# A change to a kernel

A Trainium2 kernel in raw Bass. Each change is traced through the code before it is run; then its result is given, and at the end why.

## The inputs

From the reference program:

~~~python
kernel_name = 'mk_xattn_seq_d1_seqx_r4_dbc7b7'
~~~

The reference program's inputs, by name, type and shape:

~~~text
x: float32 [16, 128, 320]
ctx_2048: float32 [16, 128, 512]
L0_xattn_to_q_w: float32 [320, 320]
L0_xattn_to_k_w: float32 [512, 320]
L0_xattn_to_v_w: float32 [512, 320]
L0_xattn_to_k_object_w: float32 [512, 320]
L0_xattn_to_v_object_w: float32 [512, 320]
L0_xattn_to_k_others_w: float32 [512, 320]
L0_xattn_to_v_others_w: float32 [512, 320]
L0_xattn_to_k_ip_w: float32 [512, 320]
L0_xattn_to_v_ip_w: float32 [512, 320]
L0_xattn_to_out_w: float32 [320, 320]
L0_xattn_to_out_b: float32 [320]
~~~

## The kernel

This version passes the check below. Parts that the changes do not touch are left out, as marked.

~~~python
from contextlib import ExitStack
import numpy as np
import concourse.bass as bass
from concourse import mybir
F32 = mybir.dt.float32
F32R = mybir.dt.float32r
BF16 = mybir.dt.bfloat16
ALU = mybir.AluOpType
ACT = mybir.ActivationFunctionType
AX_X = mybir.AxisListType.X
B, S, C, CA = 16, 128, 320, 512
H, HD = 20, 16
G = 4
N_TXT, N_OBJ, N_OTH = 77, 4, 4
N_IP = S - N_TXT - N_OBJ - N_OTH
N_BIG = N_TXT + N_IP
N_SML = N_OBJ
PAIRS = B // 2
T2 = 2 * S
SCALE = 1.0 / float(np.sqrt(HD))
KC = CA // 128
XC = [128, 128, C - 256]
HT = 4
NT = H // HT
SLOTS_Q = [0, 0, 0, 1, 1, 2]
SLOTS_K = [0, 1, 2, 0, 1, 0]
KS = 16 * len(SLOTS_Q)
# ... lines 28 to 33 stand in the diff
class Pair:
    def __init__(self, index, parity, use):
        self.i, self.par, self.use = index, parity, use
def pair(i):
    return Pair(i, i % 2, i // 2)
def build(nc, xT, xn, cM, cS, wq, wkt, wvt, wki, wvi, wko, wvo, wkh, wvh, wo, bo, ident_d, krow_d, ind_d, out):
    ctx = ExitStack()
    with ctx:
        def sb(name, shape, dt=F32):
            return ctx.enter_context(nc.sbuf_tensor(name, shape, dt))
        def ps(name, shape):
# ... lines 45 to 78 stand in the diff
        vip = sb("vip", [2 * N_IP, C])
        vsm_then_os = sb("vsm_then_os", [128, 2 * C])
        vsm = vsm_then_os[0:B * N_SML, :].rearrange("p (g n) -> p g n", g=2)
        vs_dram = nc.dram_tensor("vs_dram", (PAIRS, 2, 2 * N_SML, C), F32, kind="Internal").ap()
        nm = sb("nm", [128, H, G])
        nmr = sb("nmr", [128, 2, G, HH])
        mp = sb("mp", [128, 2, 3, G, HH], BF16)
        mT = sb("mT", [MR, 2, 128], BF16)
        pT = wks_then_pT[:, :].rearrange("p (t j s) -> p t j s", t=NT, j=HT)
# ... lines 88 to 98 stand in the diff
        ps_p = [ps(f"ps_p{k}", [128, 512]) for k in range(2)]
        w_ks, w_vs, w_q, w_k, w_v, w_o = (sem(n) for n in ("w_ks", "w_vs", "w_q", "w_k", "w_v", "w_o"))
        consts, zeros, spread_in, krow_in = sem("consts"), sem("zeros"), sem("spread_in"), sem("krow_in")
        w_hi, w_lo, x_hi, x_lo, c_hi, c_lo = (sem(n) for n in ("w_hi", "w_lo", "x_hi", "x_lo", "c_hi", "c_lo"))
        x_in = [sem(f"x_in{p}") for p in range(2)]
        c_in = [sem(f"c_in{p}") for p in range(2)]
        xn_in = [sem(f"xn_in{b}") for b in range(2)]
        casts = sem("casts")
        q_done, k_done, v_done = sem("q_done"), sem("k_done"), sem("v_done")
        q_hi, k_hi, q_rest, k_rest = sem("q_hi"), sem("k_hi"), sem("q_rest"), sem("k_rest")
        q_mid, k_mid, k_small = sem("q_mid"), sem("k_mid"), sem("k_small")
        q_parts, k_parts = sem("q_parts"), sem("k_parts")
        q_st = [sem(f"q_st{p}") for p in range(2)]
        k_st = [sem(f"k_st{p}") for p in range(2)]
        v_put, vip_out = sem("v_put"), sem("vip_out")
        v_in = [sem(f"v_in{p}") for p in range(2)]
        s_done, s_max, m_chain, m_parts = sem("s_done"), sem("s_max"), sem("m_chain"), sem("m_parts")
# ... lines 116 to 121 stand in the diff
        sm_k, sm_v, sm_hi, sm_rest, sm_mid, sm_parts, sm_vout, sm_dram = (
            sem(n) for n in ("sm_k", "sm_v", "sm_hi", "sm_rest", "sm_mid", "sm_parts", "sm_vout", "sm_dram"))
        block = ctx.enter_context(nc.Block())
        @block.sync
        def _(sp):
            xn_v = xn.rearrange("(p b q) n -> p b q n", b=2, q=S)
            out_v = out.rearrange("(p b q) n -> p b q n", b=2, q=S)
            def addresses(i, *tensors):
                if not isinstance(i, int):
# ... lines 131 to 138 stand in the diff
            def load_next(q):
                addresses(q.i, xT, cM)
                sp.wait_ge(v_done, 3 * (q.i - 1))
                load_tokens(q.i, q.par)
            def stack(q, parts, slots, to, part_done, done):
                for c in range(2):
                    for part in range(3):
                        sp.wait_ge(part_done[part], 2 * q.i + 1 + c)
                        for n in [n for n in range(len(slots)) if slots[n] == part]:
                            rows = slice(16 * n, 16 * n + 16)
                            if c == 0:
                                sp.dma_start(to[q.par][rows, 0:16, :], parts[:, part, 0:2, :]).then_inc(done[q.par], 16)
                            else:
                                sp.dma_start(to[q.par][rows, 16:H, :], parts[0:XC[2], part, 2, :]).then_inc(done[q.par], 16)
# ... lines 153 to 173 left out
            def step(q, a, first=False):
# ... lines 175 to 186 left out
                if q is not None:
                    if not (isinstance(q.i, int) and q.i < 2):
                        sp.wait_ge(pv_done, 2 * NT * (q.i - 1))
                    spread_v(q)
# ... lines 191 to 198 stand in the diff
            sp.dma_start(cT_sb[:, 0, :, :], cM[0].rearrange("(k p) t -> p k t", p=128)).then_inc(c_in[0], 16)
            for g, wk in enumerate((wkt, wki)):
                sp.dma_start(wk_sb[g][:, :, :], wk.rearrange("(k p) n -> p k n", p=128)).then_inc(w_k, 16)
            for g, wv in enumerate((wvo, wvh)):
                sp.dma_start(wvs_sb[:, g, :, :], wv.rearrange("(k p) n -> p k n", p=128)).then_inc(w_vs, 16)
# ... lines 204 to 209 stand in the diff
            sp.dma_start(bias[:, :], bo.partition_broadcast(128)).then_inc(consts, 16)
            stack_k(pair(0))
# ... lines 212 to 219 stand in the diff
                             .to_broadcast([MS, H, T2])).then_inc(krow_in, 16)
            sp.wait_ge(sm_vout, 2)
            for g in range(2):
                sp.dma_start(vs_dram.rearrange("p b r n -> (p b) r n")[:, g * N_SML:(g + 1) * N_SML, :],
                             vsm[:, g, :]).then_inc(sm_dram, 16)
            sp.wait_ge(sm_dram, 32)
# ... lines 226 to 231 stand in the diff
            with sp.Fori(0, (PAIRS - 4) // 2) as j:
                load_next(Pair(4 + 2 * j, 0, 2 + j))
# ... lines 234 to 236 left out
            step(pair(PAIRS - 1), PAIRS - 2)
            step(None, PAIRS - 1)
            store(PAIRS - 1, 1)
            for b in range(2):
# ... lines 241 to 264 stand in the diff
                for c in range(2):
                    mm = q_chunk(q, ps_p[0][:, c * T2:(c + 1) * T2], c)
                mm.then_inc(q_done, 1)
            def project_q2(q):
                if not (isinstance(q.i, int) and q.i == 0):
                    pe.wait_ge(k_rest, 2 * q.i + 2)
                q_chunk(q, ps_p[1][0:XC[2], 0:T2], 2).then_inc(q_done, 1)
            def k_chunk(q, bank, at, c):
                w = XC[c]
                view = ps_p[bank][0:w, at:at + T2].rearrange("p (b t) -> p b t", b=2)
                for g, (t0, n) in enumerate(((0, N_TXT), (N_TXT, N_IP))):
                    rhs = cT_sb[:, q.par, :, 2 * t0:2 * (t0 + n)].rearrange("p k (b t) -> p k b t", b=2)
                    for k in range(KC):
                        mm = nc.tensor.matmul(view[:, :, t0:t0 + n], wk_sb[g][:, k, c * 128:c * 128 + w],
                                              rhs[:, k, :, :], start=(k == 0), stop=(k == KC - 1))
                return mm
            def project_k01(q, c):
# ... lines 282 to 288 left out
                else:
                    k_chunk(q, 0, T2, 1).then_inc(k_done, 1)
# ... lines 291 to 296 left out
            def project_v(q, n):
# ... lines 298 to 301 left out
                else:
                    pe.wait_ge(v_put, 2 * q.i + 1)
# ... lines 304 to 316 stand in the diff
                if t >= 2:
                    pe.wait_ge(s_max, NT * n + t - 1)
# ... lines 319 to 323 left out
                for j in range(HT):
                    h = t * HT + j
                    mm = nc.tensor.matmul(ps_s[t % 2][:, j, :], qst[a.par][0:KS, h, b * S:(b + 1) * S],
                                          kst[a.par][0:KS, h, b * S:(b + 1) * S], start=True, stop=True)
                mm.then_inc(s_done, 1)
            def turn_maxima(a, b):
                n = 2 * a.i + b
                pe.wait_ge(m_parts, n + 1)
                for half in range(2):
                    mm = nc.tensor.matmul(ps_s[1][0:MR, half, :], mp[:, half, :, :, :].rearrange("p a g h -> p (a g h)"),
                                          identb[:, :], start=True, stop=True)
                mm.then_inc(mt_done, 1)
            def exp_tile(a, b, t, fresh, last=False):
                n = 2 * a.i + b
                bank = t_bank(b, 1 + t)
                if last and t < 2:
                    pe.wait_ge(t_exp, NT * n + t - 1)
                    if b == 0 and t == 0:
                        pe.wait_ge(res_done, n - 1)
                elif t >= 2:
# ... lines 344 to 350 stand in the diff
                    pe.wait_ge(m_st, 16 * (n + 1))
                for j in range(HT):
                    h = t * HT + j
                    mm = nc.tensor.matmul(ps_t[bank][:, j, :], kst[a.par][:, h, b * S:(b + 1) * S],
                                          qst[a.par][:, h, b * S:(b + 1) * S], start=True, stop=True)
                mm.then_inc(t_done, 1)
            def value_tile(a, b, t, fresh):
                n = 2 * a.i + b
                bank = (n0(b) + t) % 2
                if not (fresh and t < 2):
                    pe.wait_ge(o_norm, NT * n + t - 1)
                if t == 0:
                    pe.wait_ge(v_put, 2 * (a.i + 1))
                    pe.wait_ge(v_in[a.par], N_VDMA * (a.use + 1))
                pe.wait_ge(t_exp, NT * n + t + 1)
                for j in range(HT):
                    h = t * HT + j
                    mm = nc.tensor.matmul(ps_o[bank][:, j * OW:(j + 1) * OW], pT[:, t, j, :],
                                          vbd[:, a.par, b, :, h * HD:(h + 1) * HD], start=True, stop=True)
                mm.then_inc(pv_done, 1)
            def turn_heads(n, b, last=False):
# ... lines 372 to 378 stand in the diff
                    bank = ps_t[t_bank(b, 0)][:, :, :].rearrange("p j t -> p (j t)")
# ... lines 380 to 402 stand in the diff
                if nxt is not None:
                    if nb == 0:
                        pe.wait_ge(q_st[nxt.par], RELAY * (nxt.use + 1))
                        pe.wait_ge(k_st[nxt.par], RELAY * (nxt.use + 1))
                    score_tile(nxt, nb, 0, False)
                    score_tile(nxt, nb, 1, False)
                for t in range(NT):
                    value_tile(a, b, t, fresh)
                    if t + 2 < NT:
                        exp_tile(a, b, t + 2, fresh)
# ... lines 413 to 423 stand in the diff
                    pe.wait_ge(k_st[0], RELAY)
                    for t in range(2):
# ... lines 426 to 436 left out
                if first:
                    pe.wait_ge(casts, 3)
                    turn_maxima(a, 0)
                    pe.wait_ge(w_lo, 4)
                    project_q01(q)
                    project_q2(q)
                    pe.wait_ge(krow_in, 32)
                    for t in range(2):
# ... lines 445 to 451 stand in the diff
                    if q is not None:
                        project_q01(q)
                    exp_tile(a, 0, 1, False)
                    if q is not None:
# ... lines 456 to 471 left out
            for g in range(2):
                for c in range(3):
# ... lines 474 to 476 left out
                    for k in range(KC):
                        mm = nc.tensor.matmul(view[:, :, g * N_SML:(g + 1) * N_SML],
# ... lines 479 to 486 left out
            for g in range(2):
                for k in range(KC):
                    mm = nc.tensor.matmul(ps_o[g][0:B * N_SML, 0:C], cS_sb[:, k, g * B * N_SML:(g + 1) * B * N_SML],
                                          wvs_sb[:, g, k, :], start=(k == 0), stop=(k == KC - 1))
                mm.then_inc(sm_v, 1)
# ... lines 492 to 501 left out
            turn_heads(n, 0, last=True)
            for t in range(2):
                exp_tile(a, 0, t, False, last=True)
                score_tile(a, 1, 3 + t, False)
# ... lines 506 to 517 stand in the diff
                        exp_tile(a, 1, t, False, last=True)
            turn_heads(B, 0, last=True)
            output(B, 0, last=True)
        @block.scalar
        def _(act):
            def q_high(q, c):
                act.wait_ge(q_done, 2 * q.i + 1 + c)
                if c == 0:
                    if not (isinstance(q.i, int) and q.i == 0):
                        act.wait_ge(q_st[1 - q.par], RELAY * (q.use + q.par))
                    nc.scalar.activation(qp[:, 0, 0:2, :].rearrange("p c t -> p (c t)"), ps_p[0][:, :],
                                         ACT.Copy).then_inc(q_hi, 1)
                else:
                    nc.scalar.activation(qp[0:XC[2], 0, 2, :], ps_p[1][0:XC[2], 0:T2], ACT.Copy).then_inc(q_hi, 1)
            def k_high(q, c):
                act.wait_ge(k_done, 2 * q.i + 1 + c)
                if c == 0:
# ... lines 535 to 537 left out
                    dst = kp[:, 0, 0:2, :, :].rearrange("p c b t -> p (c b) t")
# ... lines 539 to 545 left out
            def q_middle(q, c):
                act.wait_ge(q_rest, 2 * q.i + 1 + c)
                rows, cs = (128, slice(0, 2)) if c == 0 else (XC[2], slice(2, 3))
                nc.scalar.activation(qp[0:rows, 1, cs, :], qr[0:rows, cs, :], ACT.Copy).then_inc(q_mid, 1)
            def k_middle(q, c):
                act.wait_ge(k_rest, 2 * q.i + 1 + c)
                rows, cs = (128, slice(0, 2)) if c == 0 else (XC[2], slice(2, 3))
                nc.scalar.activation(kp[0:rows, 1, cs, :, 0:N_BIG].rearrange("p c b t -> p (c b) t"),
                                     kr[0:rows, cs, :, :].rearrange("p c b t -> p (c b) t"), ACT.Copy).then_inc(k_mid, 1)
            def v_text(q, b):
                act.wait_ge(v_done, 3 * q.i + 1 + b)
                nc.scalar.activation(vbd[0:N_TXT, q.par, b, 0, :], ps_p[b][0:N_TXT, 0:C], ACT.Copy).then_inc(v_put, 1)
            def v_image(q):
                act.wait_ge(v_done, 3 * q.i + 3)
                if not (isinstance(q.i, int) and q.i == 0):
                    act.wait_ge(v_in[1 - q.par], N_VDMA * (q.use + q.par))
                nc.scalar.activation(vip[:, :], ps_p[0][0:2 * N_IP, 0:C], ACT.Copy).then_inc(vip_out, 1)
# ... lines 563 to 571 stand in the diff
                if not (first_pair(a) and b == 0):
                    act.wait_ge(m_st, 16 * n)
                nc.scalar.activation(mT[:, :, :], ps_s[1][0:MR, 0:2, :], ACT.Copy).then_inc(mt_out, 1)
# ... lines 575 to 577 left out
            def exponentials(a, b, t, fresh):
                n = 2 * a.i + b
                bank = t_bank(b, 1 + t)
                act.wait_ge(t_done, NT * n + t + 1)
                if not fresh:
                    act.wait_ge(pv_done, NT * (n - 1) + t + 1)
# ... lines 584 to 593 stand in the diff
                nc.scalar.activation(cT_h[0][:, :, :], cT_sb[:, q.par, :, :], ACT.Copy).then_inc(c_hi, 1)
# ... lines 595 to 637 left out
            q_high(pair(0), 0)
# ... lines 639 to 646 stand in the diff
                                 ACT.Copy).then_inc(sm_hi, 1)
# ... lines 648 to 651 left out
            k_middle(pair(0), 1)
# ... lines 653 to 658 stand in the diff
            act.wait_ge(zeros, 1)
# ... lines 660 to 665 left out
            with act.Fori(0, (PAIRS - 2) // 2) as j:
                step(Pair(2 + 2 * j, 0, 1 + j), Pair(1 + 2 * j, 1, j))
                step(Pair(3 + 2 * j, 1, 1 + j), Pair(2 + 2 * j, 0, 1 + j))
            a = pair(PAIRS - 1)
# ... lines 670 to 676 stand in the diff
                    exponentials(a, b, t, False)
            heads_out(B, 0, last=True)
        @block.vector
        def _(dve):
            def q_low(q, c):
# ... lines 682 to 684 left out
                if c == 0:
                    nc.vector.tensor_tensor(qr[:, 0:2, :].rearrange("p c t -> p (c t)"), ps_p[0][:, :],
                                            qp[:, 0, 0:2, :].rearrange("p c t -> p (c t)"), ALU.subtract).then_inc(q_rest, 1)
                else:
                    nc.vector.tensor_tensor(qr[0:XC[2], 2, :], ps_p[1][0:XC[2], 0:T2], qp[0:XC[2], 0, 2, :],
                                            ALU.subtract).then_inc(q_rest, 1)
            def k_low(q, c):
# ... lines 692 to 694 left out
                if c == 0:
                    src = ps_p[0][:, :].rearrange("p (m t) -> p m t", t=S)
                    hi = kp[:, 0, 0:2, :, :].rearrange("p c b t -> p (c b) t")
                    dst = kr[:, 0:2, :, :].rearrange("p c b t -> p (c b) t")
# ... lines 699 to 715 left out
            def split_maxima(a, b, link):
# ... lines 717 to 727 left out
                else:
                    dve.wait_ge(m_chain, 3 * n + 3)
                    nc.vector.tensor_tensor(mp[:, :, 2, :, :], nmr[:, :, :, :], mp[:, :, 1, :, :], ALU.subtract).then_inc(m_parts, 1)
            def heads_of(bank):
                return ps_o[bank][:, 0:HT * OW].rearrange("p (j w) -> p j w", w=OW)
            def invert(a, b, t):
                n = 2 * a.i + b
                bank = (n0(b) + t) % 2
                dve.wait_ge(pv_done, NT * n + t + 1)
                nc.vector.reciprocal(rz[:, bank, :, :], heads_of(bank)[:, :, G * HD:G * HD + G]).then_inc(z_inv, 1)
            def normalise(a, b, t, fresh):
                n = 2 * a.i + b
                bank = (n0(b) + t) % 2
                if t == 0 and not fresh and not (first_pair(a) and b == 1):
                    dve.wait_ge(o_sum, n - 1)
                dve.wait_ge(z_inv, NT * n + t + 1)
                nc.vector.tensor_tensor(og[:, b, t * HT:(t + 1) * HT, :, :].rearrange("p j g d -> p (j g) d"),
# ... lines 745 to 750 stand in the diff
                flat = ps_p[1][:, :] if last else ps_t[t_bank(b, NT + 1)][:, :, :].rearrange("p j t -> p (j t)")
                nc.vector.tensor_tensor(res[:, 1 - b, :], flat[:, 0:C], xb[:, 1 - b, :], ALU.add).then_inc(res_done, 1)
            def attend(a, b, fresh, nxt, nb, low=None):
                if nxt is not None:
# ... lines 755 to 772 left out
                if not fresh:
# ... lines 774 to 776 left out
                        dve.wait_ge(stored[1], 16 * (a.i - 1))
                    result(2 * a.i + b, b)
            def step(q, a, first=False):
                if q is not None:
                    if first:
                        for t in range(NT):
                            maxima(a, 0, t, True)
                            maxima_small(t)
                        for link in range(4):
# ... lines 786 to 793 stand in the diff
            for c in range(2):
                q_low(pair(0), c)
            dve.wait_ge(sm_hi, 1)
            nc.vector.tensor_tensor(ksr.rearrange("p c b r -> p (c b r)"), small_k[:, 0:384],
                                    ksm[:, 0, :, :, :].rearrange("p c b r -> p (c b r)"), ALU.subtract).then_inc(sm_rest, 1)
            dve.wait_ge(sm_rest, 1)
            nc.vector.tensor_copy(ksm[:, 1, :, :, :], ksr).then_inc(sm_mid, 1)
            dve.wait_ge(sm_mid, 1)
            nc.vector.tensor_tensor(ksm[:, 2, :, :, :], ksr, ksm[:, 1, :, :, :], ALU.subtract).then_inc(sm_parts, 1)
# ... lines 803 to 812 stand in the diff
            dve.wait_ge(consts, 48)
            nc.vector.tensor_copy(identb[:, :], ident[:, :]).then_inc(casts, 1)
            nc.vector.tensor_copy(krow[:, :], krow_f[:, :]).then_inc(casts, 1)
            step(pair(1), pair(0), first=True)
            step(pair(2), pair(1))
            step(pair(3), pair(2))
            with dve.Fori(0, (PAIRS - 4) // 2) as j:
                step(Pair(4 + 2 * j, 0, 2 + j), Pair(3 + 2 * j, 1, 1 + j))
                step(Pair(5 + 2 * j, 1, 2 + j), Pair(4 + 2 * j, 0, 2 + j))
            a = pair(PAIRS - 1)
# ... lines 823 to 828 stand in the diff
                        split_maxima(a, 1, 0)
# ... lines 830 to 832 left out
                        split_maxima(a, 1, 2)
# ... lines 834 to 841 stand in the diff
        def _(pool):
            def sum_groups(n, b):
                pool.wait_ge(o_norm, NT * (n + 1))
                g_v = og[:, b, :, :, :].rearrange("p h (x y) d -> p h x (y d)", x=2)
                s_v = os[:, :, :, :].rearrange("p h y d -> p h (y d)")
                nc.gpsimd.tensor_tensor(s_v, g_v[:, :, 0, :], g_v[:, :, 1, :], ALU.add).then_inc(o_half, 1)
                pool.wait_ge(o_half, n + 1)
                nc.gpsimd.tensor_tensor(on[:, b, :].rearrange("p (h d) -> p h d", d=HD), os[:, :, 0, :], os[:, :, 1, :],
                                        ALU.add).then_inc(o_sum, 1)
            def add_bias(a, b):
                pool.wait_ge(xn_in[b], 16 * (a + 1))
                nc.gpsimd.tensor_tensor(xb[:, b, :], xn_sb[:, b, :], bias[:, :], ALU.add).then_inc(xb_done, 1)
            def q_split(q, c):
                rows, cs = (128, slice(0, 2)) if c == 0 else (XC[2], slice(2, 3))
                pool.wait_ge(q_mid, 2 * q.i + 1 + c)
                nc.gpsimd.tensor_tensor(qp[0:rows, 2, cs, :], qr[0:rows, cs, :], qp[0:rows, 1, cs, :],
                                        ALU.subtract).then_inc(q_parts, 1)
            def k_split(q):
                for c in range(2):
                    rows, cs = (128, slice(0, 2)) if c == 0 else (XC[2], slice(2, 3))
                    def view(x):
                        return x.rearrange("p c b t -> p (c b) t")
                    rest = view(kr[0:rows, cs, :, :])
                    mid = view(kp[0:rows, 1, cs, :, 0:N_BIG])
# ... lines 866 to 876 stand in the diff
                                        ALU.subtract).then_inc(c_lo, 1)
# ... lines 878 to 912 left out
def t_bank(b, position):
    return (b * (NT + 2) + position) % 2
# ... lines 915 to 920 left out
def kernel(**inputs):
    import concourse.bacc as _bacc
    from concourse.bass_utils import run_bass_kernel_spmd as _run
    x = np.asarray(inputs["x"])
    ctx = np.asarray(inputs["ctx_2048"])
    w = {k: np.asarray(v) for k, v in inputs.items() if k.startswith("L0_xattn_")}
# ... lines 927 to 933 stand in the diff
    cM = np.ascontiguousarray(np.concatenate(big, axis=1).transpose(0, 2, 1))
    cS = np.ascontiguousarray(np.concatenate([grp[g].reshape(-1, CA) for g in (1, 2)], axis=0).T)
    group_of = np.repeat(np.arange(G), [N_TXT, N_IP, N_OBJ, N_OTH])
    krow = np.zeros((3, G, 2, S), np.float32)
    ind = np.zeros((S, H, HD), np.float32)
    for g in range(G):
        krow[:, g, :, group_of == g] = 1.0
# ... lines 941 to 952 stand in the diff
    args = []
    for name, a in arrays.items():
        args.append(nc.dram_tensor("in_" + name, a.shape, F32, kind="ExternalInput").ap())
    out = nc.dram_tensor("out_0", (B * S, C), F32, kind="ExternalOutput").ap()
# ... lines 957 to 959 left out
~~~

## The check

Each version is built for the chip and then run in the instruction-level simulator with its race detector on. The run must end, and the outputs must be finite and agree with the reference within bounds. A version can fail by a data race, a semaphore race, a deadlock, NaN or inf, wrong values, a read of memory that it has not written, or a refusal by the build. The simulator fills memory that was never written with NaN and refuses most reads of bytes that still belong to an earlier tile. The race detector takes semaphore waits and drains, with what follows from them, as order. Queue order serves between TensorE's matmuls and transposes, except in the row-tile case below; on another engine it does not order a compute instruction's write after an earlier compute instruction's read, whatever the distance. It also counts as data races, when nothing orders them, two engines on one PSUM bank and 32-partition quadrant, reads included; two matmuls from different row tiles of one tiling mode into one bank and quadrant; and two Pool instructions in which different Q7 cores both read or both write the same 16 partitions, the cores being counted from each operand's start partition. A wait on an engine's compute instruction covers its earlier compute instructions. Most reads of SBUF or PSUM bytes last written under another tensor's name are refused, padding included.

## Change 1, to the kernel above

~~~diff
--- before.py
+++ after.py
@@ -28,6 +28,7 @@
 HH = H // 2
 MS = 3 * G
 MR = MS * HH
+TERMS_C = [(128, k, i, j) for k in range(2) for i, j in ((0, 0), (0, 1), (1, 0))] + [(128, 2, 0, 0), (XC[2], 2, 1, 0)]
 OW = (G + 1) * HD
 RELAY = 12 * 16
 N_VDMA = 4 * 16
@@ -45,34 +46,40 @@
             return ctx.enter_context(nc.psum_tensor(name, shape, F32))
         def sem(name):
             return ctx.enter_context(nc.semaphore(name))
-        wq_sb = sb("wq_sb", [128, 3, C])
-        wo_sb = sb("wo_sb", [128, 3, C])
+        wq_then_on = sb("wq_then_on", [128, 3 * C])
+        wo_then_res = sb("wo_then_res", [128, 3 * C])
+        wq_sb = wq_then_on[:, :].rearrange("p (k n) -> p k n", k=3)
+        wo_sb = wo_then_res[:, :].rearrange("p (k n) -> p k n", k=3)
         wk_sb = [sb(f"wk_sb{g}", [128, KC, C]) for g in range(2)]
         wv_sb = [sb(f"wv_sb{g}", [128, KC, C]) for g in range(2)]
         wks_then_pT = sb("wks_then_pT", [128, 2 * KC * C])
         wvs_then_og = sb("wvs_then_og", [128, 2 * KC * C])
         wks_sb = wks_then_pT[:, :].rearrange("p (g k n) -> p g k n", g=2, k=KC)
         wvs_sb = wvs_then_og[:, :].rearrange("p (g k n) -> p g k n", g=2, k=KC)
+        wv_then_xn = wv_sb[0]
+        xn_sb = wv_then_xn[:, 0:2, :]
         bias = sb("bias", [128, C])
         ident = sb("ident", [128, 128])
         identb = sb("identb", [128, 128], BF16)
         krow_f = sb("krow_f", [MS, T2])
         krow = sb("krow", [MS, T2], BF16)
         wq_h = [sb(f"wq_h{k}", [128, 3, C], F32R) for k in range(2)]
+        wo_h = [sb(f"wo_h{k}", [128, 3, C], F32R) for k in range(2)]
         wv_h = [[sb(f"wv_h{g}{k}", [128, KC, C], F32R) for k in range(2)] for g in range(2)]
         xT_sb = sb("xT_sb", [128, 2, 3, T2])
         cT_sb = sb("cT_sb", [128, 2, KC, 2 * N_BIG])
-        xT_h = [sb(f"xT_h{k}", [128, 3, T2], F32R) for k in range(2)]
+        xT_h = [sb(f"xT_h{k}", [128, 3 - k, T2], F32R) for k in range(2)]
         cT_h = [sb(f"cT_h{k}", [128, KC, 2 * N_BIG], F32R) for k in range(2)]
         cS_then_xb = sb("cS_then_xb", [128, 2 * C])
         cS_sb = cS_then_xb[:, 0:2 * KC * B * N_SML].rearrange("p (k r) -> p k r", k=KC)
-        xn_sb = sb("xn_sb", [128, 2, C])
         xb = cS_then_xb[:, :].rearrange("p (b n) -> p b n", b=2)
         qp = sb("qp", [128, 3, 3, T2], BF16)
         kp = sb("kp", [128, 3, 3, 2, S], BF16)
         ksm = sb("ksm", [128, 3, 3, B, 2 * N_SML], BF16)
         qr = sb("qr", [128, 3, T2])
-        kr = sb("kr", [128, 3, 2, N_BIG])
+        kr_all = sb("kr", [128, 3 * 2 * N_BIG])
+        kr = kr_all[:, :].rearrange("p (c b t) -> p c b t", c=3, b=2)
+        ksr = kr_all[:, 0:3 * B * 2 * N_SML].rearrange("p (c b r) -> p c b r", c=3, b=B)
         qst = [sb(f"qst{p}", [KS + MS, H, T2], BF16) for p in range(2)]
         kst = [sb(f"kst{p}", [KS + MS, H, T2], BF16) for p in range(2)]
         vbd = sb("vbd", [128, 2, 2, G + 1, C])
@@ -88,11 +95,9 @@
         rz = sb("rz", [128, 2, HT, G])
         og = wvs_then_og[:, :].rearrange("p (b h g d) -> p b h g d", b=2, h=H, g=G)
         os = vsm_then_os[:, :].rearrange("p (h y d) -> p h y d", h=H, y=2)
-        on = sb("on", [128, 2, H * HD])
-        ksr_then_oT = sb("ksr_then_oT", [128, 2 * 3 * 128])
-        ksr = ksr_then_oT[:, 0:3 * 2 * B * N_SML].rearrange("p (c b r) -> p c b r", c=3, b=B)
-        oT = ksr_then_oT[:, :].rearrange("p (b c q) -> p b c q", b=2, c=3)
-        res = sb("res", [128, 2, C])
+        on = wq_then_on[:, 0:2 * H * HD].rearrange("p (b n) -> p b n", b=2)
+        oT = [sb(f"oT{k}", [128, 2, 3 - k, 128], F32R) for k in range(2)]
+        res = wo_then_res[:, 0:2 * C].rearrange("p (b n) -> p b n", b=2)
         ps_s = [ps(f"ps_s{k}", [128, HT, S]) for k in range(2)]
         ps_t = [ps(f"ps_t{k}", [128, HT, S]) for k in range(2)]
         ps_o = [ps(f"ps_o{k}", [128, 512]) for k in range(2)]
@@ -116,6 +121,7 @@
         mt_done, mt_out, m_st = sem("mt_done"), sem("mt_out"), sem("m_st")
         t_done, t_exp, pv_done = sem("t_done"), sem("t_exp"), sem("pv_done")
         z_inv, o_norm, o_half, o_sum = sem("z_inv"), sem("o_norm"), sem("o_half"), sem("o_sum")
+        ot_low = sem("ot_low")
         ot_done, ot_out, out_done, xb_done, res_done = (
             sem(n) for n in ("ot_done", "ot_out", "out_done", "xb_done", "res_done"))
         stored = [sem(f"stored{b}") for b in range(2)]
@@ -131,8 +137,7 @@
                     for t in tensors:
                         sp.snap(i * (t.size() // t.shape[0]) * 4)
             def load_x_turned(i, p):
-                sp.dma_start(xT_sb[:, p, 0:2, :], xT[i, 0:256, :].rearrange("(k p) t -> p k t", p=128)).then_inc(x_in[p], 16)
-                sp.dma_start(xT_sb[0:XC[2], p, 2, :], xT[i, 256:C, :]).then_inc(x_in[p], 16)
+                sp.dma_start(xT_sb[:, p, :, :], xT[i].rearrange("(k p) t -> p k t", p=128)).then_inc(x_in[p], 16)
             def load_tokens(i, p):
                 load_x_turned(i, p)
                 sp.dma_start(cT_sb[:, p, :, :], cM[i].rearrange("(k p) t -> p k t", p=128)).then_inc(c_in[p], 16)
@@ -191,8 +196,7 @@
                 if a is not None:
                     store(a, 0)
             load_x_turned(0, 0)
-            sp.dma_start(wq_sb[:, 0:2, :], wq[0:256, :].rearrange("(k p) n -> p k n", p=128)).then_inc(w_q, 16)
-            sp.dma_start(wq_sb[0:XC[2], 2, :], wq[256:C, :]).then_inc(w_q, 16)
+            sp.dma_start(wq_sb[:, :, :], wq.rearrange("(k p) n -> p k n", p=128)).then_inc(w_q, 16)
             sp.dma_start(cS_sb[:, :, :], cS.rearrange("(k p) t -> p k t", p=128)).then_inc(w_ks, 16)
             for g, wk in enumerate((wko, wkh)):
                 sp.dma_start(wks_sb[:, g, :, :], wk.rearrange("(k p) n -> p k n", p=128)).then_inc(w_ks, 16)
@@ -204,6 +208,7 @@
             for g, wv in enumerate((wvt, wvi)):
                 sp.dma_start(wv_sb[g][:, :, :], wv.rearrange("(k p) n -> p k n", p=128)).then_inc(w_v, 16)
             load_tokens(1, 1)
+            sp.dma_start(wo_sb[:, :, :], wo.rearrange("(k p) n -> p k n", p=128)).then_inc(w_o, 16)
             stack_q(pair(0))
             sp.dma_start(ident[:, :], ident_d).then_inc(consts, 16)
             sp.dma_start(krow_f[:, :], krow_d).then_inc(consts, 16)
@@ -212,8 +217,6 @@
             for p in range(2):
                 for b in range(2):
                     sp.dma_start(vbd[:, p, b, G, :], ind_d).then_inc(spread_in, 16)
-            sp.dma_start(wo_sb[:, 0:2, :], wo[0:256, :].rearrange("(k p) n -> p k n", p=128)).then_inc(w_o, 16)
-            sp.dma_start(wo_sb[0:XC[2], 2, :], wo[256:C, :]).then_inc(w_o, 16)
             sp.wait_ge(casts, 3)
             for p in range(2):
                 sp.dma_start(kst[p][KS:KS + MS, :, :], krow[:, :].rearrange("r (o t) -> r o t", o=1)
@@ -226,6 +229,7 @@
             sp.wait_ge(zeros, 1)
             spread_v(pair(0))
             load_next(pair(2))
+            sp.wait_ge(w_lo, 4)
             step(pair(1), 0, first=True)
             load_next(pair(3))
             step(pair(2), 1)
@@ -241,24 +245,19 @@
                 sp.wait_ge(stored[b], 16 * PAIRS)
         @block.tensor
         def _(pe):
-            def passes(q, plain, halves, m):
+            def q_chunk(q, to, c):
+                cols = slice(c * 128, c * 128 + XC[c])
                 if isinstance(q.i, int) and q.i == 0:
-                    return [plain]
-                (s, t) = halves
-                return [(s[0], t[0]), (s[0], t[1]), (s[1], t[0])]
-            def q_chunk(q, to, c):
-                w, pairs = XC[c], passes(q, (wq_sb, xT_sb[:, q.par, :, :]), (wq_h, [x[:, :, :] for x in xT_h]), None)
-                n = 0
-                for wt, xt in pairs:
-                    for k in range(3):
-                        mm = nc.tensor.matmul(to, wt[0:XC[k], k, c * 128:c * 128 + w], xt[0:XC[k], k, :],
-                                              start=(n == 0), stop=(n == 3 * len(pairs) - 1))
-                        n += 1
+                    terms = [(wq_sb[0:XC[k], k, cols], xT_sb[0:XC[k], q.par, k, :]) for k in range(3)]
+                else:
+                    terms = [(wq_h[i][0:rows, k, cols], xT_h[j][0:rows, k, :]) for rows, k, i, j in TERMS_C]
+                for n, (w, x) in enumerate(terms):
+                    mm = nc.tensor.matmul(to, w, x, start=(n == 0), stop=(n == len(terms) - 1))
                 return mm
             def project_q01(q):
                 if isinstance(q.i, int) and q.i == 0:
-                    pe.wait_ge(w_q, 32)
-                    pe.wait_ge(x_in[0], 32)
+                    pe.wait_ge(w_q, 16)
+                    pe.wait_ge(x_in[0], 16)
                 else:
                     pe.wait_ge(k_rest, 2 * q.i + 1)
                     pe.wait_ge(x_lo, 2 * q.i)
@@ -304,13 +303,13 @@
                 if n == 0 and not (isinstance(q.i, int) and q.i == 0):
                     pe.wait_ge(c_lo, q.i)
                 t0, m = [(0, N_TXT), (N_TXT, N_TXT), (2 * N_TXT, 2 * N_IP)][n]
-                pairs = passes(q, (cT_sb[:, q.par, :, :], wv_sb[n // 2]), ([c[:, :, :] for c in cT_h], wv_h[n // 2]), m)
-                left = KC * len(pairs)
-                for ct, wt in pairs:
-                    for k in range(KC):
-                        mm = nc.tensor.matmul(ps_p[n % 2][0:m, 0:C], ct[:, k, t0:t0 + m], wt[:, k, :],
-                                              start=(left == KC * len(pairs)), stop=(left == 1))
-                        left -= 1
+                if isinstance(q.i, int) and q.i == 0:
+                    terms = [(cT_sb[:, 0, k, t0:t0 + m], wv_sb[n // 2][:, k, :]) for k in range(KC)]
+                else:
+                    terms = [(cT_h[i][:, k, t0:t0 + m], wv_h[n // 2][j][:, k, :])
+                             for k in range(KC) for i, j in ((0, 0), (0, 1), (1, 0))]
+                for i, (ct, wv) in enumerate(terms):
+                    mm = nc.tensor.matmul(ps_p[n % 2][0:m, 0:C], ct, wv, start=(i == 0), stop=(i == len(terms) - 1))
                 mm.then_inc(v_done, 1)
             def score_tile(a, b, t, fresh):
                 n = 2 * a.i + b
@@ -344,7 +343,7 @@
                     pe.wait_ge(t_exp, NT * n + t - 1)
                 elif not fresh:
                     if t == 1:
-                        pe.wait_ge(ot_out, n)
+                        pe.wait_ge(ot_low, n)
                     elif not (first_pair(a) and b == 1):
                         pe.wait_ge(res_done, n - 1)
                 if t == 0:
@@ -372,7 +371,7 @@
                 if last:
                     bank = ps_p[0][:, :]
                     if b == 1 or n == B:
-                        pe.wait_ge(ot_out, n - 1)
+                        pe.wait_ge(ot_low, n - 1)
                     else:
                         pe.wait_ge(vip_out, PAIRS)
                 else:
@@ -380,23 +379,25 @@
                     pe.wait_ge(t_exp, NT * n)
                 pe.wait_ge(o_sum, n)
                 for c in range(3):
-                    mm = nc.tensor.transpose(bank[0:XC[c], c * 128:(c + 1) * 128],
-                                             on[:, 1 - b, c * 128:c * 128 + XC[c]], ident[:, :])
+                    heads = on[:, 1 - b, c * 128:c * 128 + XC[c]]
+                    if c == 2:
+                        heads = heads.rearrange("p (o d) -> p o d", o=1).to_broadcast([128, 2, XC[2]])
+                    mm = nc.tensor.transpose(bank[:, c * 128:(c + 1) * 128], heads, ident[:, :])
                 mm.then_inc(ot_done, 1)
-            def output(n, b, last=False, chunks=range(3)):
+            def output(n, b, last=False, part=TERMS_C):
                 bank = ps_p[1][:, :] if last else ps_t[t_bank(b, NT + 1)][:, :, :].rearrange("p j t -> p (j t)")
-                if 0 in chunks:
+                if part[0] == TERMS_C[0]:
                     if not last:
                         pe.wait_ge(t_exp, NT * n + NT - 1)
                     elif b == 1 or n == B:
                         pe.wait_ge(res_done, n - 1)
                     else:
                         pe.wait_ge(v_put, 2 * PAIRS)
-                    pe.wait_ge(ot_out, n)
-                for c in chunks:
-                    mm = nc.tensor.matmul(bank[:, 0:C], oT[0:XC[c], 1 - b, c, :], wo_sb[0:XC[c], c, :],
-                                          start=(c == 0), stop=(c == 2))
-                if 2 in chunks:
+                    pe.wait_ge(ot_low, n)
+                for rows, k, i, j in part:
+                    mm = nc.tensor.matmul(bank[:, 0:C], oT[j][0:rows, 1 - b, k, :], wo_h[i][0:rows, k, :],
+                                          start=((rows, k, i, j) == TERMS_C[0]), stop=((rows, k, i, j) == TERMS_C[-1]))
+                if part[-1] == TERMS_C[-1]:
                     mm.then_inc(out_done, 1)
             def attend(a, b, fresh, nxt, nb):
                 n = 2 * a.i + b
@@ -413,11 +414,11 @@
                         if nxt is not None:
                             score_tile(nxt, nb, t + 2, False)
                 if not fresh:
-                    output(n, b, chunks=range(2))
+                    output(n, b, part=TERMS_C[:6])
                 if nxt is not None:
                     turn_maxima(nxt, nb)
                 if not fresh:
-                    output(n, b, chunks=range(2, 3))
+                    output(n, b, part=TERMS_C[6:])
             def step(q, a, first=False):
                 if first:
                     pe.wait_ge(q_st[0], RELAY)
@@ -445,7 +446,6 @@
                         exp_tile(a, 0, t, True)
                     pe.wait_ge(spread_in, 64)
                     pe.wait_ge(consts, 48)
-                    pe.wait_ge(w_o, 32)
                 else:
                     turn_heads(2 * a.i, 0)
                     exp_tile(a, 0, 0, False)
@@ -506,12 +506,12 @@
             for b in range(2):
                 for t in range(NT):
                     value_tile(a, b, t, False)
-                    if t == 1 and b == 0:
-                        turn_maxima(a, 1)
                     if t == 1 and b == 1:
                         turn_heads(n + 1, 1, last=True)
                     if t + 2 < NT:
                         exp_tile(a, b, t + 2, False)
+                    if t == 1 and b == 0:
+                        turn_maxima(a, 1)
                 output(n + b, b, last=True)
                 if b == 0:
                     for t in range(2):
@@ -563,9 +563,8 @@
             def heads_out(n, b, last=False):
                 act.wait_ge(ot_done, n)
                 flat = ps_p[0][:, :] if last else ps_t[t_bank(b, 0)][:, :, :].rearrange("p j t -> p (j t)")
-                dst = oT[:, 1 - b, :, :].rearrange("p c t -> p (c t)")
-                nc.scalar.activation(dst[:, 0:256], flat[:, 0:256], ACT.Copy)
-                nc.scalar.activation(dst[0:XC[2], 256:384], flat[0:XC[2], 256:384], ACT.Copy).then_inc(ot_out, 1)
+                dst = oT[0][:, 1 - b, :, :].rearrange("p c t -> p (c t)")
+                nc.scalar.activation(dst, flat[:, 0:384], ACT.Copy).then_inc(ot_out, 1)
             def maxima_out(a, b):
                 n = 2 * a.i + b
                 act.wait_ge(mt_done, n + 1)
@@ -584,10 +583,9 @@
                 nc.scalar.activation(pT[:, t, :, :], ps_t[bank][:, :, :], ACT.Exp, scale=SCALE)\
                   .then_inc(t_exp, 1)
             def high_halves(q):
-                act.wait_ge(x_in[q.par], 32 * (q.use + 1))
+                act.wait_ge(x_in[q.par], 16 * (q.use + 1))
                 act.wait_ge(q_done, 2 * q.i)
-                nc.scalar.activation(xT_h[0][:, 0:2, :], xT_sb[:, q.par, 0:2, :], ACT.Copy).then_inc(x_hi, 1)
-                nc.scalar.activation(xT_h[0][0:XC[2], 2, :], xT_sb[0:XC[2], q.par, 2, :], ACT.Copy).then_inc(x_hi, 1)
+                nc.scalar.activation(xT_h[0][:, :, :], xT_sb[:, q.par, :, :], ACT.Copy).then_inc(x_hi, 1)
             def high_context(q):
                 act.wait_ge(c_in[q.par], 16 * (q.use + 1))
                 act.wait_ge(v_done, 3 * q.i)
@@ -639,8 +637,7 @@
             q_middle(pair(0), 0)
             q_high(pair(0), 1)
             q_middle(pair(0), 1)
-            nc.scalar.activation(wq_h[0][:, 0:2, :], wq_sb[:, 0:2, :], ACT.Copy).then_inc(w_hi, 1)
-            nc.scalar.activation(wq_h[0][0:XC[2], 2, :], wq_sb[0:XC[2], 2, :], ACT.Copy).then_inc(w_hi, 1)
+            nc.scalar.activation(wq_h[0][:, :, :], wq_sb[:, :, :], ACT.Copy).then_inc(w_hi, 1)
             act.wait_ge(sm_k, 1)
             small_k = ps_s[0][:, :, :].rearrange("p j t -> p (j t)")
             nc.scalar.activation(ksm[:, 0, :, :, :].rearrange("p c b r -> p (c b r)"), small_k[:, 0:384],
@@ -653,6 +650,8 @@
             act.wait_ge(w_v, 32)
             for g in range(2):
                 nc.scalar.activation(wv_h[g][0][:, :, :], wv_sb[g][:, :, :], ACT.Copy).then_inc(w_hi, 1)
+            act.wait_ge(w_o, 16)
+            nc.scalar.activation(wo_h[0][:, :, :], wo_sb[:, :, :], ACT.Copy).then_inc(w_hi, 1)
             for g in range(2):
                 act.wait_ge(sm_v, g + 1)
                 nc.scalar.activation(vsm[:, g, :], ps_o[g][0:B * N_SML, 0:C], ACT.Copy).then_inc(sm_vout, 1)
@@ -670,7 +669,7 @@
             heads_out(B - 2, 0, last=True)
             for b in range(2):
                 for t in range(NT):
-                    if t == 3 and b == 0:
+                    if t == 4 and b == 0:
                         maxima_out(a, 1)
                     if t == 3 and b == 1:
                         heads_out(B - 1, 1, last=True)
@@ -745,6 +744,14 @@
                                         heads_of(bank)[:, :, 0:G * HD].rearrange("p j (g d) -> p j g d", g=G),
                                         rz[:, bank, :, :].rearrange("p j (g o) -> p j g o", o=1).to_broadcast([128, HT, G, HD]),
                                         ALU.mult).then_inc(o_norm, 1)
+            def heads_low(n, b, last=False):
+                dve.wait_ge(ot_out, n)
+                flat = ps_p[0][:, :] if last else ps_t[t_bank(b, 0)][:, :, :].rearrange("p j t -> p (j t)")
+                low = slice(XC[2], 128)
+                nc.vector.tensor_tensor(oT[1][:, 1 - b, :, :].rearrange("p c t -> p (c t)"), flat[:, 0:256],
+                                        oT[0][:, 1 - b, 0:2, :].rearrange("p c t -> p (c t)").bitcast(F32), ALU.subtract)
+                nc.vector.tensor_tensor(oT[0][low, 1 - b, 2, :], flat[low, 256:384],
+                                        oT[0][low, 1 - b, 2, :].bitcast(F32), ALU.subtract).then_inc(ot_low, 1)
             def result(n, b, last=False):
                 dve.wait_ge(out_done, n)
                 dve.wait_ge(xb_done, n)
@@ -786,8 +793,12 @@
                             split_maxima(a, 0, link)
                     for c in range(2):
                         k_low(q, c)
+                if not first:
+                    heads_low(2 * a.i, 0)
+                if q is not None:
                     q_low(q, 0)
                 attend(a, 0, first, a, 1, q)
+                heads_low(2 * a.i + 1, 1)
                 attend(a, 1, False, q, 0)
             small_k = ps_s[0][:, :, :].rearrange("p j t -> p (j t)")
             nc.vector.memset(small_k, 0.0).then_inc(casts, 1)
@@ -803,10 +814,9 @@
             for c in range(2):
                 k_low(pair(0), c)
             dve.wait_ge(w_hi, 4)
-            nc.vector.tensor_tensor(wq_h[1][:, 0:2, :], wq_sb[:, 0:2, :], wq_h[0][:, 0:2, :].bitcast(F32),
-                                    ALU.subtract).then_inc(w_lo, 1)
-            nc.vector.tensor_tensor(wq_h[1][0:XC[2], 2, :], wq_sb[0:XC[2], 2, :], wq_h[0][0:XC[2], 2, :].bitcast(F32),
-                                    ALU.subtract).then_inc(w_lo, 1)
+            for full, halves in ((wq_sb, wq_h), (wo_sb, wo_h)):
+                nc.vector.tensor_tensor(halves[1][:, :, :], full[:, :, :], halves[0][:, :, :].bitcast(F32),
+                                        ALU.subtract).then_inc(w_lo, 1)
             for g in range(2):
                 nc.vector.tensor_tensor(wv_h[g][1][:, :, :], wv_sb[g][:, :, :], wv_h[g][0][:, :, :].bitcast(F32),
                                         ALU.subtract).then_inc(w_lo, 1)
@@ -823,6 +833,8 @@
             for t in range(NT):
                 maxima(a, 1, t, False)
                 maxima_small(t)
+                if t == 2:
+                    heads_low(B - 2, 0, last=True)
             for b in range(2):
                 for t in range(NT):
                     if t == 0 and b == 0:
@@ -834,8 +846,11 @@
                     normalise(a, b, t, False)
                     if t == 0 and b == 0:
                         split_maxima(a, 1, 3)
+                    if t == 1 and b == 1:
+                        heads_low(B - 1, 1, last=True)
                 dve.wait_ge(stored[1 - b], 16 * (PAIRS - 2 + b))
                 result(B - 2 + b, b, last=True)
+            heads_low(B, 0, last=True)
             dve.wait_ge(stored[1], 16 * (PAIRS - 1))
             result(B, 0, last=True)
         @block.gpsimd
@@ -866,11 +881,12 @@
                     pool.wait_ge(k_mid, 2 * q.i + 1 + c)
                     nc.gpsimd.tensor_tensor(view(kp[0:rows, 2, cs, :, 0:N_BIG]), rest, mid, ALU.subtract).then_inc(k_parts, 1)
             def low_halves(q):
-                for c in range(2):
-                    rows, cs = (128, slice(0, 2)) if c == 0 else (XC[2], slice(2, 3))
-                    pool.wait_ge(x_hi, 2 * q.i - 1 + c)
-                    nc.gpsimd.tensor_tensor(xT_h[1][0:rows, cs, :], xT_sb[0:rows, q.par, cs, :],
-                                            xT_h[0][0:rows, cs, :].bitcast(F32), ALU.subtract).then_inc(x_lo, 1)
+                low = slice(XC[2], 128)
+                pool.wait_ge(x_hi, q.i)
+                nc.gpsimd.tensor_tensor(xT_h[1][:, :, :], xT_sb[:, q.par, 0:2, :],
+                                        xT_h[0][:, 0:2, :].bitcast(F32), ALU.subtract).then_inc(x_lo, 1)
+                nc.gpsimd.tensor_tensor(xT_h[0][low, 2, :], xT_sb[low, q.par, 2, :],
+                                        xT_h[0][low, 2, :].bitcast(F32), ALU.subtract).then_inc(x_lo, 1)
             def low_context(q):
                 pool.wait_ge(c_hi, q.i)
                 nc.gpsimd.tensor_tensor(cT_h[1][:, :, :], cT_sb[:, q.par, :, :], cT_h[0][:, :, :].bitcast(F32),
@@ -927,7 +943,9 @@
     p = "L0_xattn_to_"
     cols = [(2 * h + c) * HD + d for c in range(2) for d in range(HD) for h in range(8)]
     cols += [(16 + h) * HD + d for d in range(HD) for h in range(H - 16)]
-    xT = np.ascontiguousarray(x.reshape(PAIRS, T2, C).transpose(0, 2, 1))
+    def twice(a):
+        return np.ascontiguousarray(np.concatenate([a, a[..., 256:C, :]], axis=-2))
+    xT = twice(x.reshape(PAIRS, T2, C).transpose(0, 2, 1))
     e = [0, N_TXT, N_TXT + N_OBJ, N_TXT + N_OBJ + N_OTH, S]
     grp = [ctx[:, e[g]:e[g + 1], :] for g in range(G)]
     big = [grp[g].reshape(PAIRS, -1, CA) for g in (0, 3)]
@@ -941,12 +959,12 @@
         ind[group_of == g, :, g] = 1.0
     arrays = {
         "xT": xT, "xn": np.ascontiguousarray(x.reshape(B * S, C)), "cM": cM, "cS": cS,
-        "wq": np.ascontiguousarray(w[p + "q_w"][:, cols]),
+        "wq": twice(w[p + "q_w"][:, cols]),
         "wkt": np.ascontiguousarray(w[p + "k_w"][:, cols]), "wvt": w[p + "v_w"],
         "wki": np.ascontiguousarray(w[p + "k_ip_w"][:, cols]), "wvi": w[p + "v_ip_w"],
         "wko": np.ascontiguousarray(w[p + "k_object_w"][:, cols]), "wvo": w[p + "v_object_w"],
         "wkh": np.ascontiguousarray(w[p + "k_others_w"][:, cols]), "wvh": w[p + "v_others_w"],
-        "wo": w[p + "out_w"], "bo": w[p + "out_b"],
+        "wo": twice(w[p + "out_w"]), "bo": w[p + "out_b"],
         "ident": np.eye(128, dtype=np.float32), "krow": krow.reshape(MS, T2), "ind": ind.reshape(S, C),
     }
     nc = _bacc.Bacc("TRN2", target_bir_lowering=False, num_devices=1)
~~~

### Trace

1. The diff, in order.
   - `TERMS_C` lists (rows, chunk, weight half, data half).
   - `wq_sb`/`on` share `wq_then_on`, `wo_sb`/`res` share `wo_then_res`, and `xn_sb` becomes a slice of `wv_sb[0]`. `wo_h` is new and `xT_h[1]` loses a chunk.
   - `ksr` moves from `ksr_then_oT` into `kr_all`, the storage of `kr`. `oT` becomes two F32R tensors.
   - `ot_low` is a new semaphore.
   - The x, wq and wo loads become one DMA each, of 384 rows. The wo load moves earlier, and SP gains `sp.wait_ge(w_lo, 4)`.
   - `q_chunk`, `project_v` and `output` use term lists. PE waits on `ot_out` become waits on `ot_low`. The third head transpose reads a broadcast operand.
   - Tail: `turn_maxima(a, 1)` comes after `exp_tile`, and `maxima_out` moves from t=3 to t=4.
   - ACT: single copies for heads, x and wq, plus a wo copy.
   - DVE: `heads_low` is added, and the wq/wo lows run in a loop.
   - Pool: `low_halves` becomes one 128-partition instruction and one on partitions 64-127.
   - Host: `twice` duplicates rows 256-319.

2. Arithmetic of the terms. `twice` gives 320+64=384 rows, so `(k p)` with p=128 gives k=3. In chunk 2, rows 0-63 and 64-127 hold the same values. After the low pass, `xT_h[0][64:128, 2]` holds the low half. Term (128,2,0,0) then gives whi·xhi + whi·xlo, and (64,2,1,0) adds wlo·xhi. Chunks 0 and 1 have their three terms each. `xT_h[1]` and `oT[1]` are indexed only with k<2. `output` starts on `TERMS_C[0]`, stops on `TERMS_C[-1]`, and its split 6+2 covers all eight. The values are right.

3. Counts. `x_in` rises 16 per load: pair 0 waits 16, and `high_halves` waits 16·(use+1). `x_hi` rises once per pair and Pool waits `q.i`. `x_lo` still rises twice per pair, matching `pe.wait_ge(x_lo, 2 * q.i)`. `w_hi` is wq 1, wv 2, wo 1 = 4. `w_lo` is wq, wo, wv0, wv1 = 4. All agree.

4. Is `xn_sb` loaded over a live `wv_sb[0]`? Plain reads of it by PE end with `v_done`=2, and `load_next(pair(2))` waits for 3. The ACT reads precede `w_hi`=4 and the DVE reads precede `w_lo`=4. `sp.wait_ge(w_lo, 4)` stands before the first `step`, so this closes.

5. `on` over `wq_sb`, and `res` over `wo_sb`. PE waits `w_lo` 4 before the first value tile. Pool writes `on` after `o_norm`, which follows `pv_done`. DVE writes `res` after `out_done`, also from PE behind `w_lo`. Sizes are 640 of 960 columns in both cases. Both close.

6. `ot_low`. `heads_out` increments `ot_out`. `heads_low` waits for it, reads the PSUM bank, writes `oT[1]` and rows 64-127 of `oT[0]`, and increments `ot_low` on its second instruction, whose completion covers the first. `exp_tile` t=1 uses `t_bank(b, 2)`, the parity of position 0, and waits `ot_low` n, so PE does not overwrite the bank under DVE's read. The next `heads_out` into the same slot waits `ot_done`, which PE raises after the older `output`. The second instruction has one PSUM and one SBUF input, and its in-place elements coincide. This closes.

7. Ordering cycles. In a regular step DVE issues `k_low`, then `heads_low`, then `q_low`. PE's `project_q01` needs `k_rest` from the earlier `k_low`, and `exp_tile` t=1 needs `ot_low`. No cycle appears. In the tail, PE reaches `turn_maxima` after `exp_tile` 3, and `exp_tile` 4 is issued by PE only later, so `maxima_out` before exponential 4 matches.

8. Broadcast transpose: `on` [128,64] is read as [128,2,64] with step 0, giving 128 columns for a [128,128] output. The partition dimension steps normally. The Trainium skill does not say that a repeated stationary column is refused, so the builder's shape check remains unknown.

9. `ksr` now occupies columns 0-383 of `kr_all`, and `kr` is 3·2·120=720 columns. `k_low(pair(0), 0)` writes `kr[:, 0:2]`, columns 0-479. Who last reads `ksr`? DVE itself, in `tensor_tensor(ksm[:, 2, ...], ksr, ksm[:, 1, ...], ...).then_inc(sm_parts, 1)`. The next DVE lines are `for c in range(2): k_low(pair(0), c)`. No printed wait on `sm_parts` stands between. On DVE, queue order does not order a write after an earlier read. The head of `k_low` is left out, and it might carry a wait that leads back to `sm_parts`; the lines printed show none. Before the change the two were different tensors, so none was needed. This is a likely race.

10. Pool `low_halves`. The first instruction has operands `xT_h[1][:, :, :]`, `xT_sb[:, q.par, 0:2, :]` and `xT_h[0][:, 0:2, :]`, all starting at partition 0 with 128 partitions. The second has operands `xT_h[0][low, 2, :]`, `xT_sb[low, ...]`, with low = 64:128. Counted from each operand's start partition, the first puts partitions 64-79 on core 4, and the second puts them on core 0. Likewise 80-95 go to core 5 and core 1, up to 112-127 on cores 7 and 3. Is there a wait between them? The code has only `pool.wait_ge(x_hi, q.i)` before the first. The first one's `x_lo` is incremented but Pool does not wait for it before the second.

11. Does Pool queue order close step 10? The Trainium skill's page on the GPSIMD engine says consecutive Pool instructions are no barrier between the Q7 cores, and that a wait on the producer's semaphore is what orders them. The bytes of the two differ, but the check counts different cores both reading or both writing the same 16 partitions. Both instructions read, and both write, partitions 64-127. Every earlier split printed, such as `q_split` with `rows` 128 or 64, starts at partition 0 and keeps core k on the same partitions. The new slice is the first printed one to start at 64. Nothing orders the pair, already at q.i=1.

12. Space: new are `wo_h` 7680 and `oT` 5120 bytes per partition. Gone are `xn_sb`, `on` and `res` at 2560 each, `ksr_then_oT` 3072 and 1024 of `xT_h[1]`. The net is +1024 bytes. The full total is not formed here.

13. Weighing. Values, counts and the larger aliases hold. Likely unordered pairs remain. In setup, DVE's write of `kr` comes over its own last read of `ksr`, subject to unseen lines at the head of `k_low`. In `low_halves`, fully printed, two Pool instructions put different cores on partitions 64-127 with no wait between. The `kr` pair would be met first, and the Pool pair stands on every schedule. The forecast is that the race detector reports a data race; a refusal of the broadcast transpose is the lesser alternative.

Verdict before the run: it fails with a data race (chance of passing: 9 in 100).

### Result

The version was refused by the build.

~~~text
AssertionError: matmul: the stationary operand (lhsT) lowers to [[960, 128], [0, 2], [1, 64]], which must be a [K, M] pattern with exactly one free dimension (got 3 dims including the partition dim); slice or rearrange lhsT so its free dims merge (the compiler back end: "RHS AP can only have one free dimension")
  line 246, in build: @block.tensor
  line 495, in _: step(pair(1), pair(0), first=True)
  line 461, in step: turn_heads(2 * a.i + 1, 1)
  line 385, in turn_heads: mm = nc.tensor.transpose(bank[:, c * 128:(c + 1) * 128], heads, ident[:, :])
~~~

## Trying a fix

Step 8 left this open. `to_broadcast([128, 2, XC[2]])` turns the third `heads` into [[960, 128], [0, 2], [1, 64]]: 960 is the row of `wq_then_on`, and steps 0 and 1 cannot merge, so two free dims remain where a stationary operand may have one. The repair must put heads 256-319 on PSUM rows 0-63 and 64-127 with plain slices. Columns 192-319 put them on rows 64-127; a second transpose of 256-319 replaces rows 0-63, and both outputs start at partition 0. The build stopped before any race check, so the patch also orders the Pool instructions of steps 10 and 11 and, for step 9's likely race, the overwrite of `ksr`.

~~~diff
--- before.py
+++ after.py
@@ -379,9 +379,6 @@
                     pe.wait_ge(t_exp, NT * n)
                 pe.wait_ge(o_sum, n)
-                for c in range(3):
-                    heads = on[:, 1 - b, c * 128:c * 128 + XC[c]]
-                    if c == 2:
-                        heads = heads.rearrange("p (o d) -> p o d", o=1).to_broadcast([128, 2, XC[2]])
-                    mm = nc.tensor.transpose(bank[:, c * 128:(c + 1) * 128], heads, ident[:, :])
+                for c, at, w in ((0, 0, 128), (1, 128, 128), (2, 192, 128), (2, 256, XC[2])):
+                    mm = nc.tensor.transpose(bank[0:w, c * 128:(c + 1) * 128], on[:, 1 - b, at:at + w], ident[:, :])
                 mm.then_inc(ot_done, 1)
             def output(n, b, last=False, part=TERMS_C):
@@ -812,4 +809,5 @@
             dve.wait_ge(sm_mid, 1)
             nc.vector.tensor_tensor(ksm[:, 2, :, :, :], ksr, ksm[:, 1, :, :, :], ALU.subtract).then_inc(sm_parts, 1)
+            dve.wait_ge(sm_parts, 1)
             for c in range(2):
                 k_low(pair(0), c)
@@ -886,6 +884,8 @@
                 nc.gpsimd.tensor_tensor(xT_h[1][:, :, :], xT_sb[:, q.par, 0:2, :],
                                         xT_h[0][:, 0:2, :].bitcast(F32), ALU.subtract).then_inc(x_lo, 1)
+                pool.wait_ge(x_lo, 2 * q.i - 1)
                 nc.gpsimd.tensor_tensor(xT_h[0][low, 2, :], xT_sb[low, q.par, 2, :],
                                         xT_h[0][low, 2, :].bitcast(F32), ALU.subtract).then_inc(x_lo, 1)
+                pool.wait_ge(x_lo, 2 * q.i)
             def low_context(q):
                 pool.wait_ge(c_hi, q.i)
~~~

Every stationary slice now has one free dim, and queue order makes the narrow transpose land after the wide one. `ot_done` still rises once, on the last transpose. `x_lo` reaches 2i-1 and 2i inside `low_halves`, so both Pool waits are satisfiable and separate the shifted cores from the instructions on either side. The `sm_parts` wait covers DVE's own read. No space is added. The remaining risk is a cycle or a race through left-out lines around `heads_low` and the new aliases. Chance of passing: 77 in 100.

The patched version passed the check.

The run confirms that the plain slices build and that the twice-written chunk gives right values; the patched version was not run on a chip. It cures the refusal and keeps the doubled rows, at the price of a fourth transpose in each `turn_heads`. The waits on `x_lo` and `sm_parts` were not tested alone, so neither is proven necessary. The one on `sm_parts` rests on the left-out head of `k_low` and may only add order.

## Why change 1 failed

The rule comes from the message: a matmul's stationary operand has exactly one free dimension, and `nc.tensor.transpose` passes its input in that place. Two free dims like [0, 2] and [1, 64] merge only when the outer step equals the inner count times the inner step, here 64 and not 0. Before the change the third transpose read `on[:, 1 - b, c * 128:c * 128 + XC[c]]`, a dense run, so the rule was met.

On a chip. The build refuses this version, so no program exists and nothing reaches a chip.

The trace in hindsight. Step 8 went wrong. It had the operand, "read as [128,2,64] with step 0", but checked only the column count and the partition step, and left the builder's check as unknown. The other stationary slices in the hunks of the change, such as `wq_h[i][0:rows, k, cols]`, have one dense free dimension. Step 13 therefore ranked the refusal below two run-time races, although a refusal by the build comes before any run.

Step 9 called the `ksr`/`kr` overlap a likely race. The build refused this version before any run, and the patched version has a wait on `sm_parts` there, so neither result decides it. Whether the head of `k_low` already orders the pair is not seen.

Steps 10 and 11 describe two Pool instructions with shifted start partitions. That is sound by the check's rule, but the failing version never ran. The patched version waits on `x_lo` between the two and after the second, and it passed; the pair without those waits was not tried.

To carry over. When a change feeds a matmul or transpose a broadcast or rearranged stationary operand, write out its [step, count] pairs and check that the free dimensions merge into one; a step of 0 over a dense run does not.
